# A change to a kernel

A Trainium2 kernel in raw Bass. Each change is traced through the code before it is run; then its result is given, and at the end why.

## The inputs

From the reference program:

~~~python
kernel_name = 'mk_seq_preln_d2_jaxref_r8_b31a83'
~~~

The reference program's inputs, by name, type and shape:

~~~text
L0_attn_x: float32 [16, 256, 128]
L0_attn_Wqkv: float32 [128, 384]
L0_attn_bqkv: float32 [384]
L0_attn_Wout: float32 [128, 128]
L0_attn_bout: float32 [128]
L0_ffn_wf: float32 [128, 128]
L0_ffn_uf: float32 [128, 128]
L0_ffn_bf: float32 [128]
L0_ffn_wi: float32 [128, 128]
L0_ffn_ui: float32 [128, 128]
L0_ffn_bi: float32 [128]
L0_ffn_wc: float32 [128, 128]
L0_ffn_uc: float32 [128, 128]
L0_ffn_bc: float32 [128]
L0_ffn_wo: float32 [128, 128]
L0_ffn_uo: float32 [128, 128]
L0_ffn_bo: float32 [128]
L0_ffn_in_c: float32 [128]
L1_attn_w_qkv: float32 [384, 128]
L1_attn_w_out: float32 [128, 128]
L1_ffn_Wr: float32 [128, 16]
L1_ffn_br: float32 [16]
L1_ffn_W1: float32 [16, 128, 256]
L1_ffn_b1: float32 [16, 256]
L1_ffn_W2: float32 [16, 256, 128]
L1_ffn_b2: float32 [16, 128]
~~~

## The kernel

This version passes the check below. Parts that the changes do not touch are left out, as marked.

~~~python
from contextlib import ExitStack
import concourse.bass as bass
from concourse import mybir
F32 = mybir.dt.float32
BF16 = mybir.dt.bfloat16
I32 = mybir.dt.int32
U32 = mybir.dt.uint32
ALU = mybir.AluOpType
ACT = mybir.ActivationFunctionType
AX = mybir.AxisListType
P = 128
B = 16
S = 256
D = 128
H = 16
HD = D // H
TT = S // P
EPS = 1e-5
NG = 4
SIDES = 2
SLOT = 16
WEIGHED_IN = {3: (0, 1), 5: (2, 3), 7: (4, 5)}
RING = 3
PARTS = 3
HALF = 2
ROWS = 64
MAX_ROW = ROWS - PARTS
# ... lines 28 to 33 stand in the diff
IDLE_AT_END = 10
IDLE_IN_FILL = {-1: 14}
TWO_ONES = 1.0 + 0x3F80 / 2 ** 23
class Signal:
    def __init__(self, nc, ctx, name, per=1):
        self.sem = ctx.enter_context(nc.semaphore(name))
        self.per = per
    def at(self, b, part=None):
        value = b * self.per + (self.per if part is None else part)
        assert not isinstance(value, int) or value > 0
        return value
    def due(self, b, part=None):
        value = b * self.per + (self.per if part is None else part)
        return not isinstance(value, int) or value > 0
def steady(eng, t):
    eng.nop(nofuse=True)
def both_tokens(X, b):
# ... lines 51 to 113 left out
def attention_and_recurrence(nc, ctx, t, out_dbg=None):
    def sb(name, shape, dt=F32):
        return ctx.enter_context(nc.sbuf_tensor(name, shape, dt))
    def sig(name, per=1):
        return Signal(nc, ctx, name, per)
    with ExitStack() as scope:
# ... lines 120 to 123 left out
        X, XN2T, state, carry = t["X"], t["XN2T"], t["state"], t["carry"]
# ... lines 125 to 129 left out
        gates_w, gates_u, gates_uh = tmp("gates_w", [P, 3, D]), tmp("gates_u", [P, 3, D]), tmp("gates_uh", [P, 3, D])
        gates_b, gates_bh = tmp("gates_b", [P, 3]), tmp("gates_bh", [P, 3])
# ... lines 132 to 140 left out
        QS = [tmp(f"QS_{r}", [P, H // HALF, S], BF16) for r in range(RING)]
        KS = [tmp(f"KS_{r}", [P, H // HALF, S], BF16) for r in range(RING)]
        V = [tmp(f"V_{r}", [P, TT, H, 32]) for r in range(RING)]
        negmax = [tmp(f"negmax_{r}", [P, TT, HALF, H // HALF]) for r in range(RING)]
# ... lines 145 to 147 left out
        probs = [tmp(f"probs_{r}", [P, HALF, 2, S]) for r in range(4)]
        OT = [tmp(f"OT_{r}", [P, SIDES, S]) for r in range(RING)]
# ... lines 150 to 154 left out
        xn2T = tmp("xn2T", [P, S])
        gate = tmp("gate", [P, 2, S])
        carried = tmp("carried", [P, 2, S])
        p_exp = psum("p_exp", 1024)
        p_small = psum("p_small", 1024)
        p_tok, p_cell = p_small[:, 0:512], p_small[:, 512:1024]
        p_max = psum("p_max", 1024)
        p_out = psum("p_out")
        p_misc = psum("p_misc")
        scratch = [nc.dram_tensor(f"scratch_{r}", [2, PRODUCTS, HD, H * S], BF16).ap() for r in range(RING)]
# ... lines 165 to 171 left out
        fill_set = [sig(f"stack_set{r}", 2) for r in range(RING)]
        stats_a, root_a, norm_a = sig("stats_a"), sig("root_a", ROOT_STEPS), sig("norm_a", 2)
        xnT_p, xnT_s = sig("xnT_p"), sig("xnT_s")
        qk_p, qk_s = sig("qk_p"), sig("qk_s", 2)
        v_p, v_s = sig("v_p"), sig("v_s")
        split = sig("split", 4)
        parts_out = sig("parts_out", 16 * 6)
        stack_in = sig("stack_in", 16 * 2 * HALF)
        max_p, max_s = sig("max_p", UNITS), sig("max_s", UNITS)
        msplit = sig("msplit", 4)
        maxT_p, maxT_s = sig("maxT_p"), sig("maxT_s")
        maxrow_out, maxrow_in = sig("maxrow_out", 16), sig("maxrow_in", 16 * HALF)
        score_p, prob_s, pv_p = sig("score_p", 8), sig("prob_s", 8), sig("pv_p", 8)
        OT_s = sig("OT_s", SIDES)
        xb_s = sig("xb_s")
        OQ_p, rz_s, on_s = sig("OQ_p"), sig("rz_s"), sig("on_s")
        onT_p, onT_s = sig("onT_p"), sig("onT_s")
# ... lines 189 to 195 stand in the diff
        LAST = B + 5
        PEEL = 6
        def pipeline(eng, iteration):
            rounds = (B - 2 - PEEL) // RING
            for n in range(-2, PEEL):
                iteration(n, n % RING)
            with eng.Fori(0, rounds, 1) as k:
                for c in range(RING):
                    iteration(k * RING + (PEEL + c), (PEEL + c) % RING)
            for n in range(PEEL + rounds * RING, LAST):
                iteration(n, n % RING)
        def active(n, lag):
            return not isinstance(n, int) or 0 <= n - lag < B
        def at(n, first):
            return isinstance(n, int) and n == first
        def load_bias(eng, dims):
            for d in dims:
                eng.dma_start(bqk[d * H:(d + 1) * H, :], t["bqk"].rearrange("(h v d) j -> d v h j", v=HALF, d=HD)[d]).then_inc(qk_w_in.sem, 16)
# ... lines 214 to 216 left out
        last_gates = [p_misc, p_max, p_out]
        block = scope.enter_context(nc.Block())
        @block.sync
        def _(sp):
# ... lines 221 to 227 left out
            def iteration(n, r):
# ... lines 229 to 231 left out
                def write_parts(b, q, step, pieces):
                    sp.wait_ge(split.sem, split.at(b, step))
                    to = scratch[q].rearrange("j s d (h t) -> j (d h) s t", t=S)
                    for side, i, lo, hi in pieces:
                        source = part[:, 1, i:i + hi - lo, :] if side else part[:, 0, i:i + 1, :].broadcast_to([P, hi - lo, S])
                        sp.dma_start(to[side][:, lo:hi, :], source).then_inc(parts_out.sem, 16)
# ... lines 238 to 242 left out
                if active(n, 1):
                    sp.wait_ge(maxT_s.sem, maxT_s.at(n - 1))
# ... lines 245 to 248 left out
                if active(n, 1):
# ... lines 250 to 252 left out
                    for u in range(HALF):
                        row = u * ROWS + MAX_ROW
                        sp.dma_start(QS[q][row:row + PARTS, :, :], max_rows[:, u * H // HALF:(u + 1) * H // HALF, :]).then_inc(maxrow_in.sem, 16)
                if active(n, -1):
# ... lines 257 to 262 left out
                    for side, stack in ((1, KS[q]), (0, QS[q])):
                        rows = scratch[q][side].rearrange("s d c -> (s d) c")
                        for u in range(HALF):
                            sp.dma_start(stack[u * ROWS:u * ROWS + PRODUCTS * HD, :, :], rows[:, u * H // HALF * S:(u + 1) * H // HALF * S])\
                                .then_inc(stack_in.sem, 16)
                if at(n, 1):
                    sp.dma_start(X[:, 20:2 * B, :].rearrange("p (b i) d -> p b (i d)", i=TT), xv[:, 10:B, :]).then_inc(x_in[0].sem, 16)
                    sp.dma_start(gates_w[:, :, :], t["gates_w"]).then_inc(w_in.sem, 16)
# ... lines 271 to 276 left out
        def _(pool):
            identity(pool, t)
            def setup():
                pool.memset(zeros[:, :], 0.0).then_inc(setup_done.sem, 1)
                pool.wait_ge(w_in.sem, w_in.at(0))
                pool.tensor_scalar(gates_uh[:, :, :], gates_u[:, :, :], 0.5, None, ALU.mult).then_inc(setup_done.sem, 1)
                pool.tensor_scalar(gates_bh[:, :], gates_b[:, :], 0.5, None, ALU.mult).then_inc(setup_done.sem, 1)
                pool.wait_ge(setup_done.sem, 3)
                pool.tensor_scalar(state[:, :], zeros[:, :], c_start[:, 0:1], 2.0, ALU.add, ALU.mult)\
# ... lines 286 to 293 left out
            def split_max(b, q):
                pool.wait_ge(max_s.sem, max_s.at(b))
# ... lines 296 to 298 left out
                full = negmax[q][:, :, :, :].rearrange("p i v h -> p i (v h)")
# ... lines 300 to 308 left out
            def iteration(n, r):
# ... lines 310 to 325 left out
                if active(n, 4):
                    b = n - 4
                    pool.wait_ge(xn2T_s.sem, xn2T_s.at(b))
                    steady(pool, t)
                    pool.tensor_copy(XN2T[:, b, :], xn2T[:, :]).then_inc(xn2T_k.sem, 1)
# ... lines 331 to 345 left out
                if active(n, 2):
                    b, q = n - 2, (r - 2) % RING
                    if x1_s.due(b - RING):
                        pool.wait_ge(x1_s.sem, x1_s.at(b - RING))
                    steady(pool, t)
                    pool.tensor_tensor(xb[q][:, :, :], X[:, bass.ds(2 * b, 2), :],
                                       bo[:, :].rearrange("p (o d) -> p o d", o=1).broadcast_to([P, TT, D]), ALU.add)\
                        .then_inc(xb_s.sem, 1)
                if active(n, 3):
                    b, q = n - 3, r
                    pool.wait_ge(stats_b.sem, stats_b.at(b))
                    if at(b, B - 1):
                        root_begun(t, pool, mv2[q][:, :, 2], root2[q], root_b, b)
                    else:
                        inverse_root(t, pool, mv2[q][:, :, 2], root2[q], root_b, b)
                        if xn2T_p.due(b - RING):
                            pool.wait_ge(xn2T_p.sem, xn2T_p.at(b - RING))
                        layer_norm(b, mv2[q], root2[q], xn2[q], root_b, norm_b)
            pipeline(pool, iteration)
        @block.vector
        def _(dve):
            def layer_stats(b, mv, st, prev_norm):
                if prev_norm.due(b - RING):
# ... lines 369 to 381 stand in the diff
                dve.tensor_copy(part[:, :, 0, :], qk[0][:, :, :]).then_inc(split.sem, 1)
                dve.wait_ge(split.sem, split.at(0, 1))
                dve.tensor_tensor(rest[:, :, :], qk[0][:, :, :], part[:, :, 0, :], ALU.subtract).then_inc(split.sem, 1)
                dve.wait_ge(split.sem, split.at(0, 2))
                dve.tensor_copy(part[:, :, 1, :], rest[:, :, :]).then_inc(split.sem, 1)
                dve.wait_ge(split.sem, split.at(0, 3))
                dve.tensor_tensor(part[:, :, 2, :], rest[:, :, :], part[:, :, 1, :], ALU.subtract).then_inc(split.sem, 1)
            def step_cell(b):
                dve.wait_ge(gc_s.sem, gc_s.at(b))
                if at(b, 0):
                    dve.wait_ge(setup_done.sem, 4)
                dve.wait_ge(gfi_s.sem, gfi_s.at(b))
                dve.scalar_tensor_tensor(out=carried[:, :, :], in0=gate[:, :, :], scalar=1.0, in1=carry[:, :, :], op0=ALU.add, op1=ALU.mult)\
                    .then_inc(cell.sem, 1)
                dve.wait_ge(cell.sem, cell.at(b, 1))
                dve.scalar_tensor_tensor(out=state[:, :], in0=carried[:, 0, :], scalar=0.5, in1=carried[:, 1, :], op0=ALU.mult, op1=ALU.add)\
                    .then_inc(cell.sem, 1)
            def quotient(b):
                dve.wait_ge(OQ_p.sem, OQ_p.at(b))
                if onT_p.due(b - 1):
                    dve.wait_ge(onT_p.sem, onT_p.at(b - 1))
                heads = p_tok.rearrange("p (i h c) -> p i h c", i=TT, c=SLOT)
                dve.reciprocal(rz[:, :, :], heads[:, :, :, HD]).then_inc(rz_s.sem, 1)
                dve.wait_ge(rz_s.sem, rz_s.at(b))
                dve.tensor_tensor(on[:, :, :].rearrange("p i (h d) -> p i h d", d=HD), heads[:, :, :, 0:HD],
                                  rz[:, :, :].rearrange("p i (h o) -> p i h o", o=1).broadcast_to([P, TT, H, HD]), ALU.mult)\
                    .then_inc(on_s.sem, 1)
            def iteration(n, r):
                for i in range(4):
                    if at(n, (-2, -1, 0, 2)[i]):
                        dve.wait_ge(x_in[i].sem, 16)
                if at(n, PEEL - 1):
                    dve.wait_ge(x_in[0].sem, 32)
# ... lines 415 to 426 stand in the diff
                        if isinstance(n, int) and n < RING:
                            dve.wait_ge(t["v_set"].sem, 2 * n + 2)
                        if at(n, 0):
                            dve.wait_ge(bv_in.sem, bv_in.at(0))
                        dve.tensor_tensor(V[r][:, :, :, SLOT:SLOT + HD], p_tok[:, 0:S].rearrange("p (i h d) -> p i h d", i=TT, d=HD),
                                          bv[:, :].rearrange("p (o h d) -> p o h d", o=1, d=HD).broadcast_to([P, TT, H, HD]), ALU.add)\
                            .then_inc(v_s.sem, 1)
                    if s == 4 and active(n, -2):
                        q = (r + 2) % RING
                        layer_stats(n + 2, mv1[q], stats_a, norm_a)
                        if at(n, -2):
                            dve.memset(QS[0][:, :, :].bitcast(F32), 0.0).then_inc(fill_set[0].sem, 1)
                            normalized_by_vector(dve, X, mv1[0], root1[0], xn1[0], root_a, norm_a, 0)
                        if at(n, -1):
                            first_split()
                    for q in range(RING):
                        if s == 5 and at(n, (-2, -1, -1)[q]):
                            if q:
                                dve.memset(QS[q][:, :, :].bitcast(F32), 0.0).then_inc(fill_set[q].sem, 1)
                            dve.memset(KS[q][:, :, :].bitcast(F32), TWO_ONES).then_inc(fill_set[q].sem, 1)
                            dve.memset(V[q][:, :, :, :], 0.0).then_inc(t["v_set"].sem, 1)
                            dve.wait_ge(t["v_set"].sem, 2 * q + 1)
                            dve.memset(V[q][:, :, :, SLOT + HD:SLOT + HD + 1], 1.0).then_inc(t["v_set"].sem, 1)
                    if s == 6 and active(n, 3):
                        b = n - 3
                        dve.wait_ge(proj_p.sem, proj_p.at(b))
# ... lines 453 to 459 stand in the diff
                        if at(b, B - 1):
                            dve.wait_ge(xn2T_p.sem, xn2T_p.at(b - RING))
                            normalized_by_vector(dve, X, mv2[r], root2[r], xn2[r], root_b, norm_b, b)
            pipeline(dve, iteration)
        @block.scalar
        def _(act):
            act.dma_start(Wqkv[:, :], t["Wqkv"]).then_inc(wqkv_in.sem, 16)
            load_bias(act, range(HD // 2))
            act.wait_ge(wqkv_in.sem, wqkv_in.at(0))
            for j in range(2):
                act.activation(Wqk[:, j, :].rearrange("p (d v h) -> p d v h", v=HALF, h=H // HALF),
                               Wqkv[:, j * D:(j + 1) * D].rearrange("p (h v d) -> p d v h", v=HALF, d=HD), ACT.Copy).then_inc(turned.sem, 1)
            def later_loads():
                act.dma_start(bo[:, :], t["bout"].partition_broadcast(P)).then_inc(w_in.sem, 16)
                act.dma_start(Wout[:, :], t["Wout"]).then_inc(w_in.sem, 16)
            def iteration(n, r):
                for s in range(8):
                    if active(n, 2):
                        b = n - 2
                        act.wait_ge(score_p.sem, score_p.at(b, s + 1))
                        if pv_p.due(b, s - 3):
# ... lines 481 to 487 stand in the diff
                            act.wait_ge(v_p.sem, v_p.at(b - RING))
# ... lines 489 to 494 stand in the diff
                        if split.due(b - RING):
                            act.wait_ge(split.sem, split.at(b - RING))
                        if at(b, 0):
                            act.wait_ge(qk_w_in.sem, qk_w_in.at(0))
                            act.wait_ge(bias_set.sem, 1)
                        for j, sc in enumerate((SCALE, 1.0)):
                            act.activation(qk[q][:, j, :], p_misc[:, j * S:(j + 1) * S], ACT.Identity,
                                           bias=(bqk_s if j == 0 else bqk)[:, j:j + 1], scale=sc).then_inc(qk_s.sem, 1)
                        if at(n, 0):
                            later_loads()
                        if at(n, 1):
                            act.dma_start(X[:, 8:20, :].rearrange("p (b i) d -> p b (i d)", i=TT), t["x_dram"].rearrange("(b p i) d -> p b (i d)", p=P, i=TT)[:, 4:10, :]).then_inc(x_in[3].sem, 16)
                    if s == 3 and active(n, 4):
                        b = n - 4
                        act.wait_ge(xn2T_p.sem, xn2T_p.at(b))
                        if gfi_p.due(b - 1):
                            act.wait_ge(xn2T_k.sem, xn2T_k.at(b - 1))
                            last = gfi_p if active(n, 3) else gc_p
                            act.wait_ge(last.sem, last.at(b - 1))
                        act.activation(xn2T[:, :], p_cell[:, 0:S], ACT.Copy).then_inc(xn2T_s.sem, 1)
                    if s == 4 and active(n, 3):
                        b = n - 3
                        act.wait_ge(onT_p.sem, onT_p.at(b))
                        if active(n, 1):
                            act.wait_ge(maxT_p.sem, maxT_p.at(n - 1))
                        if proj_p.due(b - 1):
                            act.wait_ge(proj_p.sem, proj_p.at(b - 1))
                        act.activation(onT[:, :], (p_misc if active(n, 2) else p_exp)[:, 0:S], ACT.Copy).then_inc(onT_s.sem, 1)
                    if s == 4 and active(n, 1):
                        b = n - 1
                        act.wait_ge(maxT_p.sem, maxT_p.at(b))
                        if maxrow_in.due(b - 1):
                            act.wait_ge(maxrow_in.sem, maxrow_in.at(b - 1))
                        act.activation(maxT[:, :], p_misc[0:PARTS * H, S:S + S // 2].bitcast(BF16), ACT.Copy).then_inc(maxT_s.sem, 1)
                    if s == 5 and active(n, 2):
                        copy_out(n - 2, (r - 2) % RING, 0)
                    if s == (5 if active(n, 2) else 7) and active(n, 4):
                        b = n - 4
                        act.wait_ge(gc_p.sem, gc_p.at(b))
# ... lines 534 to 550 stand in the diff
                    if OQ_p.due(b - RING):
                        act.wait_ge(OQ_p.sem, OQ_p.at(b - RING))
                act.activation(OT[q][:, side, :], p_out[:, 0:S], ACT.Copy).then_inc(OT_s.sem, 1)
            pipeline(act, iteration)
        @block.tensor
        def _(pe):
            def scores(b, q, s):
                g, kt = s // 2, s % 2
                if prob_s.due(b, s):
                    pe.wait_ge(prob_s.sem, prob_s.at(b, s))
                for w in range(2):
                    for v in range(HALF):
                        rows, h = slice(v * ROWS, (v + 1) * ROWS), 2 * g + w
                        mm = pe.matmul(p_exp[:, (2 * v + w) * S:(2 * v + w + 1) * S], KS[q][rows, h, kt * P:(kt + 1) * P], QS[q][rows, h, :],
                                       start=True, stop=True)
                mm.then_inc(score_p.sem, 1)
            def weigh(b, q, s):
                g, kt = s // 2, s % 2
                pe.wait_ge(prob_s.sem, prob_s.at(b, s + 1))
                if s == 0:
                    pe.wait_ge(v_s.sem, v_s.at(b))
                side, lane = g // 2, g % 2
                if s % 4 == 0:
                    if OT_s.due(b, side):
                        pe.wait_ge(OT_s.sem, OT_s.at(b, side))
                values = V[q][:, kt, :, :].rearrange("p h c -> p (h c)")
                for j in range(4):
                    first = (4 * g + j) * 32 + (1 - lane) * SLOT
# ... lines 579 to 600 stand in the diff
                    pe.wait_ge(qk_s.sem, qk_s.at(n))
                pe.wait_ge(norm_a.sem, norm_a.at(c))
                turn(p_misc, xn1[qc]).then_inc(xnT_p.sem, 1)
# ... lines 604 to 626 stand in the diff
                        first = i * S + side * P
                        turned_heads = p_tok[:, first:first + P].rearrange("p (l j c) -> p j l c", l=2, j=4)
                        mm = pe.transpose(turned_heads, OT[r][:, side, i * P:(i + 1) * P], ident[:, :])
# ... lines 630 to 638 stand in the diff
                    pe.wait_ge(qk_s.sem, qk_s.at(n + 1))
                elif not active(n, 2):
                    pe.wait_ge(prob_s.sem, prob_s.at(B - 1))
                else:
                    pe.wait_ge(gfi_s.sem, gfi_s.at(n - 5))
                pe.wait_ge(on_s.sem, on_s.at(n - 3))
                turn(p_misc if active(n, 2) else p_exp, on).then_inc(onT_p.sem, 1)
            def turn_max(n):
                if not active(n, 3):
                    pe.wait_ge(qk_s.sem, qk_s.at(n + 1))
                if at(n, 1):
                    pe.wait_ge(consts.sem, t["n_consts"])
                pe.wait_ge(msplit.sem, msplit.at(n - 1))
                steady(pe, t)
                for i in range(TT):
                    mm = pe.transpose(p_misc[0:PARTS * H, S + i * P // 2:S + (i + 1) * P // 2].bitcast(BF16),
# ... lines 655 to 660 stand in the diff
                for i in range(TT):
                    mm = pe.matmul(p_tok[:, i * P:(i + 1) * P], onT[:, i * P:(i + 1) * P], Wout[:, :], start=True, stop=True)
                mm.then_inc(proj_p.sem, 1)
            def candidate(n, bank):
                b = n - 4
                if cell.due(b - 1):
                    pe.wait_ge(cell.sem, cell.at(b - 1))
                else:
                    pe.wait_ge(setup_done.sem, 4)
                if active(n, 2):
                    pe.wait_ge(xn2T_s.sem, xn2T_s.at(b))
                else:
# ... lines 673 to 691 stand in the diff
                for j in range(3):
                    pe.matmul(last_gates[j][:, 0:S], gates_w[:, j, :], xn2T[:, :], start=True, stop=False)
                pe.wait_ge(cell.sem, cell.at(b - 1))
                for j in range(3):
                    pe.matmul(last_gates[j][:, 0:S], gates_uh[:, j, :], state[:, :], start=False, stop=True).then_inc((gc_p if j == 2 else gfi_p).sem, 1)
                for _ in range(IDLE_AT_END):
# ... lines 698 to 715 stand in the diff
                        turn_max(n)
                    if active(n, 2) and active(n, 4):
                        candidate(n, p_cell)
                    if active(n, 3) and not active(n, 2):
                        project_out(n, r)
                elif s == 6:
# ... lines 722 to 732 stand in the diff
            def iteration(n, r):
                if at(n, -1):
                    pe.wait_ge(consts.sem, 1)
                for _ in range(IDLE_IN_FILL.get(n, 0) if isinstance(n, int) else 0):
                    pe.matmul(p_exp[:, 0:P], ident[:, :], ident[:, :], start=True, stop=True)
                for s in range(8):
                    if active(n, 2):
                        if s == 0:
                            pe.wait_ge(maxrow_in.sem, maxrow_in.at(n - 2))
# ... lines 742 to 749 stand in the diff
                        if u == 0:
# ... lines 751 to 757 stand in the diff
                    for u in WEIGHED_IN.get(s, ()) if active(n, 2) else ():
                        weigh(n - 2, (r - 2) % RING, u)
                    if s % 2 == 0:
                        whole_array(n, r, s)
            pipeline(pe, iteration)
E = 16
HID = 256
TOP = 2
TOKENS = B * S
REGION = TOKENS + P
TILES = 80
MOST_TILES = (TOP * TOKENS + E * (P - 1)) // P
ROW = D + 2
NOWHERE = 4 * TOKENS
PAIR = 2
STORED = 3
Z2 = 3 * D
# ... lines 775 to 786 left out
def linear_attention_and_routing(nc, ctx, t):
    def sig(name, per=1):
        return Signal(nc, ctx, name, per)
    with ExitStack() as scope:
# ... lines 791 to 794 left out
        X, XN2T, state, ident = t["X"], t["XN2T"], t["state"], t["ident"]
# ... lines 796 to 854 left out
        def active(n, lag):
            return not isinstance(n, int) or 0 <= n - lag < B
        def at(n, first):
            return isinstance(n, int) and n == first
# ... lines 859 to 981 left out
        def _(dve):
            def root_step(m, step):
# ... lines 984 to 989 left out
                else:
# ... lines 991 to 993 left out
                    elif step == 2:
# ... lines 995 to 1159 left out
        def _(act):
            def iteration(n, r):
                if active(n, 6):
# ... lines 1163 to 1167 left out
                    for i in range(TT):
                        act.activation(pay[b % STORED][:, :, i, 0:D], X[:, bass.ds(2 * b + i, 1), :].broadcast_to([P, TOP, D]), ACT.Identity,
                                       bias=root[b + 3][:, 2, TT + i:TT + i + 1], scale=root[b + 3][:, 0, TT + i:TT + i + 1]).then_inc(nm4.sem, 1)
                if active(n, 1):
# ... lines 1172 to 1175 left out
                    act.activation(hT[b % PAIR][:, :], p_h[:, 0:S], ACT.Tanh, bias=w["bo"][:, 0:1]).then_inc(h_s.sem, 1)
# ... lines 1177 to 1198 left out
                if active(n, 2):
# ... lines 1200 to 1204 left out
                    for i in range(TT):
                        act.activation(xn3[b % PAIR][:, i, :], X[:, 2 * b + i, :], ACT.Identity, bias=root[b][:, 2, i:i + 1],
                                       scale=root[b][:, 0, i:i + 1]).then_inc(nm3.sem, 1)
                if active(n, 6):
# ... lines 1209 to 1212 left out
                    for i in range(TT):
                        act.activation(odds[:, 1, i:i + 1], best[:, i, 0:1], ACT.Exp, bias=best[:, i, 1:2], scale=-1.0).then_inc(odds_s.sem, 1)
# ... lines 1215 to 1238 left out
        def _(pe):
            if t["cell"].due(B - 1):
                pe.wait_ge(t["cell"].sem, t["cell"].at(B - 1))
            pe.wait_ge(w["loaded"].sem, w["loaded"].at(0))
            def turn(dst, src):
                for i in range(TT):
                    mm = pe.transpose(dst[:, i * P:(i + 1) * P], src[:, i, 0:P], ident[:, :])
                return mm
            def iteration(n, r):
                if active(n, 5):
# ... lines 1249 to 1252 left out
                    for i in range(TT):
                        mm = pe.matmul(p_u[:, i * P:(i + 1) * P], on3T[:, i * P:(i + 1) * P], w["Wout2"][:, :], start=True, stop=True)
                    mm.then_inc(u_p.sem, 1)
# ... lines 1256 to 1281 left out
                if active(n, 4):
# ... lines 1283 to 1287 left out
                    for i in range(TT):
                        mm = pe.matmul(p_kvo[:, 0:D + H], feat[b % PAIR][:, i, D:2 * D], KVones[b % PAIR][:, i, :], start=(i == 0), stop=(i == 1))
                    mm.then_inc(kv_p.sem, 1)
# ... lines 1291 to 1301 left out
                if active(n, 6):
# ... lines 1303 to 1306 left out
                    for i in range(TT):
                        mm = pe.matmul(p_r[:, i * E:(i + 1) * E], xn4T[:, i * P:(i + 1) * P], w["Wr"][:, :], start=True, stop=True)
                    mm.then_inc(lg_p.sem, 1)
                if active(n, 4):
# ... lines 1311 to 1313 left out
                    for i in range(TT):
                        mm = pe.matmul(p_kvo[:, i * S:i * S + D + H], qfT[:, i * P:(i + 1) * P], KVm[:, :], start=True, stop=True)
                    mm.then_inc(o_p.sem, 1)
                if active(n, 0):
# ... lines 1318 to 1323 left out
                    pe.matmul(p_h[:, 0:S], uoh[:, :], state[:, :], start=False, stop=True).then_inc(z_p.sem, 1)
                if active(n, 4):
# ... lines 1326 to 1329 left out
                    elif onT3_s.due(b - 1):
                        pe.wait_ge(onT3_s.sem, onT3_s.at(b - 1))
                    turn(p_tb, on3).then_inc(onT3_p.sem, 1)
                if active(n, 2):
# ... lines 1334 to 1337 left out
                    elif x3T_s.due(b - 1):
# ... lines 1339 to 1353 left out
def experts(nc, ctx, scope, t, banks, before):
    def sig(name, per=1):
        return Signal(nc, ctx, name, per)
# ... lines 1357 to 1363 left out
    rows = [tmp(f"rows{r}", [P, 2, ROW]) for r in range(R3)]
# ... lines 1365 to 1407 left out
    def expert_pool(pool):
        def step(i, k, r):
            if i is None:
                return
            for h in range(tiles_of(i)):
# ... lines 1413 to 1415 left out
                pool.indirect_dma_start(out=back, out_offset=bass.IndirectOffsetOnAxis(ap=rows[r][:, h, D + 1:ROW].bitcast(U32), axis=0), in_=y[r][:, h, :],
                                        in_offset=None, bounds_check=TOP * TOKENS - 1, oob_is_err=False).then_inc(yout[r].sem, 16)
        pipeline(pool, step)
    def expert_sp(sp):
        sp.wait_ge(table.sem, 1)
        def step(i, k, r):
# ... lines 1422 to 1433 left out
            for h in range(tiles_of(i)):
                at = nc.s_assert_within((word >> PLACE_BITS * h) & ((1 << PLACE_BITS) - 1), 0, E * STRIDE,
                                        skip_runtime_bounds_check_because="plan_tiles clamps every place to E * STRIDE") * P
                sp.dma_start(rows[r][:, h, :], disp[bass.ds(at, P), :]).then_inc(rows_first.sem if isinstance(i, int) and i + h == 0 else rows_in[r].sem, 16)
# ... lines 1438 to 1448 left out
    def expert_dve(dve):
# ... lines 1450 to 1455 left out
        def step(i, k, r):
            if i is not None:
# ... lines 1458 to 1460 left out
                for h in range(tiles_of(i)):
                    theirs = w["expert"][:, bass.ds(es[h], 1), :].rearrange("p o c -> p (o c)").bitcast(I32)
                    done = dve.tensor_scalar(own[r][:, h, :].bitcast(I32), theirs, every_bit[:, 0:1], None, ALU.bitwise_and)
                done.then_inc(w_s.sem, 2)
            for j, q, _ in behind(i, k, r, 3):
                for h in range(2) if parted(j) else ():
                    dve.wait_ge(y_p.sem, y_p.at(j, h + 1))
                    dve.tensor_scalar(y[q][:, h, :], p_y[2 * j + h][:, 0:D], rows[q][:, h, D:D + 1], None, ALU.mult).then_inc(y_s.sem, 1)
            for j, q, kq in behind(i, k, r, 4):
# ... lines 1470 to 1475 left out
                dve.tensor_tensor(y[q][:, 0:n, :], p_y[q % 4][:, 0:n * D].rearrange("p (h d) -> p h d", h=n),
                                  rows[q][:, 0:n, D:D + 1].broadcast_to([P, n, D]), ALU.mult).then_inc(y_s.sem, 2)
# ... lines 1478 to 1495 left out
    def expert_act(act):
# ... lines 1497 to 1499 left out
        def gelued(j, q, h):
# ... lines 1501 to 1503 left out
            for c in range(2):
                done = act.activation(hid[q][:, h, c, :], p_hid[h][:, c * P:(c + 1) * P], ACT.Gelu, bias=own[q][:, h, HID + c:HID + c + 1])
            done.then_inc(hid_s.sem, 1)
# ... lines 1507 to 1512 left out
        def hidden(i, k, r):
            for j, q, _ in behind(i, k, r, 1):
# ... lines 1515 to 1518 left out
                for h in range(tiles_of(j)):
                    for c in range(2):
                        done = act.activation(hid[q][:, h, c, :], p_hid[q % 2][:, (2 * h + c) * P:(2 * h + c + 1) * P], ACT.Gelu,
                                              bias=own[q][:, h, HID + c:HID + c + 1])
                done.then_inc(hid_s.sem, 2)
        def step(i, k, r):
# ... lines 1525 to 1533 left out
            elif isinstance(i, int) and i == PARTED:
# ... lines 1535 to 1540 left out
    def expert_pe(pe):
# ... lines 1542 to 1546 left out
        def turn_of(r, h, dst):
            return pe.transpose(dst, rows[r][:, h, 0:D], ident[:, :])
        def hidden_of(q, h, c, dst):
            return pe.matmul(dst, own[q][:, h, c * P:(c + 1) * P], xT[q][:, h * P:(h + 1) * P], start=True, stop=True)
        def outputs_of(q, h, dst):
            pe.matmul(dst, w["ones16"][:, :], own_b2[q][:, h, :], start=True, stop=False)
            for c in range(2):
                first = HID + 2 + c * D
                mm = pe.matmul(dst, hid[q][:, h, c, :], own[q][:, h, first:first + D], start=False, stop=(c == 1))
            return mm
        def turn_first(i, h):
            if i + h == 0:
                pe.wait_ge(rows_first.sem, rows_first.at(0))
            elif h == 0 or i == 0:
# ... lines 1561 to 1564 left out
        def hidden_first(j, h):
# ... lines 1566 to 1570 left out
            for c in range(2):
                mm = hidden_of(j, h, c, p_hid[h][:, c * P:(c + 1) * P])
            mm.then_inc(hid_p.sem, 1)
# ... lines 1574 to 1576 left out
        def turn(i, k, r):
            if i is not None:
                pe.wait_ge(rows_in[r].sem, rows_in[r].at(k, 16 * (tiles_of(i) if r else 1)))
                pe.wait_ge(x_s.sem, banks_of(x_s, i))
                for h in range(tiles_of(i)):
                    mm = turn_of(r, h, p_x[r % 2][:, h * P:(h + 1) * P])
                mm.then_inc(x_p.sem, 2)
        def hidden(i, k, r):
            for j, q, _ in behind(i, k, r, 1):
# ... lines 1586 to 1588 left out
                for h in range(tiles_of(j)):
                    for c in range(2):
                        mm = hidden_of(q, h, c, p_hid[q % 2][:, (2 * h + c) * P:(2 * h + c + 1) * P])
                mm.then_inc(hid_p.sem, 2)
        def outputs(i, k, r):
            for j, q, _ in behind(i, k, r, 2):
                pe.wait_ge(y_s.sem, y_s.at(1, j - 1) if isinstance(j, int) and j < 2 * PARTED else y_s.at(j - 4, 2) if not isinstance(j, int) or j > 5 else y_s.at(1))
                pe.wait_ge(hid_s.sem, hid_s.at(j))
                for h in range(tiles_of(j)):
                    mm = outputs_of(q, h, p_y[q % 4][:, h * D:(h + 1) * D])
                mm.then_inc(y_p.sem, 2)
        def first(i, k, r):
# ... lines 1601 to 1611 left out
            elif i == 2:
                turn(i, k, r)
                outputs_first(1, 0)
            elif i == 3:
# ... lines 1616 to 1618 left out
            elif i == 4:
# ... lines 1620 to 1631 left out
def program(nc, x, Wqkv, bqk, bv, Wout, bout, gates_w, gates_u, gates_b, in_c, wo, uo, bo, Wqkv2, Wout2, Wr, br, W1, W2, b2, cosf, sinf, out):
    with ExitStack() as ctx:
        def sb(name, shape, dt=F32):
            return ctx.enter_context(nc.sbuf_tensor(name, shape, dt))
        t = dict(x_dram=x, Wqkv=Wqkv, bqk=bqk, bv=bv, Wout=Wout, bout=bout, gates_w=gates_w, gates_u=gates_u, gates_b=gates_b,
                 in_c=in_c, out=out)
        t["X"], t["XN2T"], t["state"] = sb("X", [P, 2 * B, D]), sb("XN2T", [P, B, S]), sb("carry", [P, 2, S])
        t["carry"] = carry = t["state"]
        t["state"] = carry[:, 0, :]
# ... lines 1641 to 1647 left out
                           before=sb("before", [P, P], BF16), ones16=sb("ones16", [P, P], BF16), iota_e=sb("iota_e", [P, E]),
# ... lines 1649 to 1660 left out
        w.update(expert=sb("expert", [P, E, EXPERT_ROW]), b_all=sb("b_all", [E, D]),
                 fill=sb("fill", [P, BLANK, ROW]))
# ... lines 1663 to 1666 left out
def kernel(**inputs):
# ... lines 1668 to 1679 left out
    laid = {
# ... lines 1681 to 1683 left out
        "gates_w": np.stack([ffn("wf").T, ffn("wi").T, ffn("wc").T], 1),
# ... lines 1685 to 1705 left out
~~~

## The check

Each version is built for the chip and then run in the instruction-level simulator with its race detector on. The run must end, and the outputs must be finite and agree with the reference within bounds. A version can fail by a data race, a semaphore race, a deadlock, NaN or inf, wrong values, a read of memory that it has not written, or a refusal by the build. The simulator fills memory that was never written with NaN and refuses most reads of bytes that still belong to an earlier tile. The race detector takes semaphore waits and drains, with what follows from them, as order. Queue order serves between TensorE's matmuls and transposes, except in the row-tile case below; on another engine it does not order a compute instruction's write after an earlier compute instruction's read, whatever the distance. It also counts as data races, when nothing orders them, two engines on one PSUM bank and 32-partition quadrant, reads included; two matmuls from different row tiles of one tiling mode into one bank and quadrant; and two Pool instructions in which different Q7 cores both read or both write the same 16 partitions, the cores being counted from each operand's start partition. A wait on an engine's compute instruction covers its earlier compute instructions. Most reads of SBUF or PSUM bytes last written under another tensor's name are refused, padding included.

## Change 1, to the kernel above

~~~diff
--- before.py
+++ after.py
@@ -28,6 +28,8 @@
 PRODUCTS = 6
 SCALE = HD ** -0.5
 UNITS = 8
+IN_SMALL = 1
+CELL = 1
 AHEAD = 5
 ROOT_STEPS = 6
 IDLE_FOR_LAST = 5
@@ -189,7 +191,7 @@
         proj_p, x1_s = sig("proj_p"), sig("x1_s")
         stats_b, root_b, norm_b = sig("stats_b"), sig("root_b", ROOT_STEPS), sig("norm_b", 2)
         xn2T_p, xn2T_s, xn2T_k = sig("xn2T_p"), sig("xn2T_s"), sig("xn2T_k")
-        gfi_p, gfi_s = sig("gfi_p"), sig("gfi_s", 2)
+        gfi_p, gfi_s = sig("gfi_p", 2), sig("gfi_s", 2)
         gc_p, gc_s = sig("gc_p"), sig("gc_s")
         cell = sig("cell", 2)
         t["cell"] = cell
@@ -369,13 +371,13 @@
                     dve.wait_ge(prev_norm.sem, prev_norm.at(b - RING))
                 steady(dve, t)
                 dve.bn_stats(mv[:, :, :], both_tokens(X, b)).then_inc(st.sem, 1)
-            def row_max(b, q, u):
+            def row_max(b, q, u, bank):
                 i, hp = u // 4, u % 4
                 dve.wait_ge(max_p.sem, max_p.at(b, u + 1))
                 if u == 0:
                     if msplit.due(b - RING):
                         dve.wait_ge(msplit.sem, msplit.at(b - RING))
-                dve.tensor_reduce(negmax[q][:, i, :, 2 * hp:2 * hp + 2], p_max[:, :].rearrange("p (v w k) -> p v w k", v=HALF, k=S),
+                dve.tensor_reduce(negmax[q][:, i, :, 2 * hp:2 * hp + 2], bank[:, :].rearrange("p (v w k) -> p v w k", v=HALF, k=S),
                                   AX.X, ALU.max, negate=True).then_inc(max_s.sem, 1)
             def first_split():
                 dve.wait_ge(qk_s.sem, qk_s.at(0))
@@ -415,12 +417,12 @@
                 for s in range(8):
                     b, q, u, on_now = unit_of(n, r, s)
                     if on_now:
-                        row_max(b, q, u)
-                    if s == 0 and active(n, 5):
+                        row_max(b, q, u, p_small if s == IN_SMALL else p_max)
+                    if s == (CELL if active(n, 2) else 0) and active(n, 5):
                         step_cell(n - 5)
                     if s == 2 and active(n, 3):
                         quotient(n - 3)
-                    if s == 1 and active(n, 0):
+                    if s == 4 and active(n, 0):
                         dve.wait_ge(v_p.sem, v_p.at(n))
                         if pv_p.due(n - RING):
                             dve.wait_ge(pv_p.sem, pv_p.at(n - RING))
@@ -453,7 +455,7 @@
                         dve.wait_ge(xb_s.sem, xb_s.at(b))
                         dve.tensor_tensor(X[:, bass.ds(2 * b, 2), :], p_tok[:, 0:S].rearrange("p (i d) -> p i d", i=TT), xb[r][:, :, :], ALU.add)\
                             .then_inc(x1_s.sem, 1)
-                    if s == 7 and active(n, 3):
+                    if s == 6 and active(n, 3):
                         b = n - 3
                         dve.wait_ge(x1_s.sem, x1_s.at(b))
                         layer_stats(b, mv2[r], stats_b, norm_b)
@@ -481,7 +483,7 @@
                             act.wait_ge(pv_p.sem, pv_p.at(b, s - 3))
                         act.activation(probs[s % 4][:, :, :, :].rearrange("p v w q -> p (v w q)"), p_exp[:, :], ACT.Exp)\
                             .then_inc(prob_s.sem, 1)
-                    if s == 0 and active(n, -1):
+                    if s == 1 and active(n, -1):
                         b, q = n + 1, (r + 1) % RING
                         act.wait_ge(xnT_p.sem, xnT_p.at(b))
                         if v_p.due(b - RING):
@@ -489,6 +491,8 @@
                         act.activation(xn1T[q][:, :], p_misc[:, 0:S], ACT.Copy).then_inc(xnT_s.sem, 1)
                     if s == 1 and active(n, 3):
                         copy_out(n - 3, r, 1)
+                    if s == 1 and active(n, 5) and active(n, 3):
+                        half_gate(n - 5, 1)
                     if s == 2 and active(n, -1):
                         b, q = n + 1, (r + 1) % RING
                         act.wait_ge(qk_p.sem, qk_p.at(b))
@@ -534,17 +538,16 @@
                         if cell.due(b - 1):
                             act.wait_ge(cell.sem, cell.at(b - 1))
                         act.activation(carry[:, 1, :], (p_cell if active(n, 2) else p_out)[:, 0:S], ACT.Tanh, bias=gates_b[:, 2:3]).then_inc(gc_s.sem, 1)
-                    if s == (7 if active(n, 2) else 5) and active(n, 4):
-                        b = n - 4
-                        act.wait_ge(gfi_p.sem, gfi_p.at(b))
-                        if cell.due(b - 1):
-                            act.wait_ge(cell.sem, cell.at(b - 1))
-                        for j in range(2):
-                            if at(b, B - 1) and j:
-                                act.wait_ge(gfi_p.sem, gfi_p.at(b) + 1)
-                            source = last_gates[j][:, 0:S] if at(b, B - 1) else p_misc[:, j * S:(j + 1) * S]
-                            act.activation(gate[:, j, :], source, ACT.Tanh, bias=gates_bh[:, j:j + 1], scale=0.5)\
-                                .then_inc(gfi_s.sem, 1)
+                    if s == (6 if active(n, 2) else 5) and active(n, 4):
+                        half_gate(n - 4, 0)
+                    if s == 5 and active(n, 4) and not active(n, 2):
+                        half_gate(n - 4, 1)
+            def half_gate(b, j):
+                act.wait_ge(gfi_p.sem, gfi_p.at(b, j + 1))
+                if cell.due(b - 1):
+                    act.wait_ge(cell.sem, cell.at(b - 1))
+                source = last_gates[j][:, 0:S] if at(b, B - 1) else p_misc[:, j * S:(j + 1) * S]
+                act.activation(gate[:, j, :], source, ACT.Tanh, bias=gates_bh[:, j:j + 1], scale=0.5).then_inc(gfi_s.sem, 1)
             def copy_out(b, q, side):
                 act.wait_ge(pv_p.sem, pv_p.at(b, 4 * side + 4))
                 if side == 0:
@@ -579,22 +582,34 @@
                     mm = pe.matmul(p_out[32 * j:32 * j + 32, 0:S], values[:, first:first + 32], probs[s % 4][:, j % HALF, j // HALF, :],
                                    start=(s % 4 == 0), stop=(s % 4 == 3))
                 mm.then_inc(pv_p.sem, 1)
-            def maxima(b, q, u):
+            def maxima(b, q, u, bank):
                 i, hp = u // 4, u % 4
                 for w in range(2):
                     for v in range(HALF):
                         rows, h = slice(v * ROWS, v * ROWS + MAX_ROW), 2 * hp + w
-                        mm = pe.matmul(p_max[:, (2 * v + w) * S:(2 * v + w + 1) * S], QS[q][rows, h, i * P:(i + 1) * P], KS[q][rows, h, :],
+                        mm = pe.matmul(bank[:, (2 * v + w) * S:(2 * v + w + 1) * S], QS[q][rows, h, i * P:(i + 1) * P], KS[q][rows, h, :],
                                        start=True, stop=True)
                 mm.then_inc(max_p.sem, 1)
             def turn(dst, src):
                 for i in range(TT):
                     mm = pe.transpose(dst[:, i * P:(i + 1) * P], src[:, i, :], ident[:, :])
                 return mm
+            def bank_free(n, s, b, u):
+                if s == IN_SMALL:
+                    if active(n, 4):
+                        pe.wait_ge(x1_s.sem, x1_s.at(n - 4))
+                    else:
+                        pe.wait_ge(v_s.sem, v_s.at(n - 1))
+                    if active(n, 5):
+                        pe.wait_ge(gc_s.sem, gc_s.at(n - 5))
+                else:
+                    done = u - 1 if s == IN_SMALL + 1 else u
+                    if max_s.due(b, done):
+                        pe.wait_ge(max_s.sem, max_s.at(b, done))
             def turn_xn1(n, r):
                 c, qc = n + 1, (r + 1) % RING
                 if active(n, 5):
-                    pe.wait_ge(gfi_s.sem, gfi_s.at(n - 5))
+                    pe.wait_ge(gfi_s.sem, gfi_s.at(n - 5, 1))
                 elif active(n, 2):
                     pe.wait_ge(maxT_s.sem, maxT_s.at(n - 2))
                 elif active(n, 0):
@@ -604,23 +619,27 @@
             def project_qk(n, r):
                 c, qc = n + 1, (r + 1) % RING
                 pe.wait_ge(xnT_s.sem, xnT_s.at(c))
+                if active(n, 5):
+                    pe.wait_ge(gfi_s.sem, gfi_s.at(n - 5))
                 if at(c, 0):
                     pe.wait_ge(turned.sem, turned.at(0))
                 for j in range(2):
                     mm = pe.matmul(p_misc[:, j * S:(j + 1) * S], Wqk[:, j, :], xn1T[qc][:, :], start=True, stop=True)
                 mm.then_inc(qk_p.sem, 1)
             def project_v(n, r):
-                if active(n, 4):
-                    pe.wait_ge(x1_s.sem, x1_s.at(n - 4))
+                if active(n, 3):
+                    pe.wait_ge(on_s.sem, on_s.at(n - 3))
+                elif active(n, 1):
+                    pe.wait_ge(max_s.sem, max_s.at(n - 1, 7))
                 for i in range(TT):
                     mm = pe.matmul(p_tok[:, i * P:(i + 1) * P], xn1T[r][:, i * P:(i + 1) * P], Wqkv[:, 2 * D:3 * D], start=True, stop=True)
                 mm.then_inc(v_p.sem, 1)
             def turn_heads(n, r):
                 b = n - 3
                 pe.wait_ge(OT_s.sem, OT_s.at(b))
-                if active(n, 0):
-                    pe.wait_ge(v_s.sem, v_s.at(n))
-                elif active(n, 4):
+                if active(n, 1):
+                    pe.wait_ge(max_s.sem, max_s.at(n - 1, 7))
+                else:
                     pe.wait_ge(x1_s.sem, x1_s.at(n - 4))
                 for i in range(TT):
                     for side in range(SIDES):
@@ -630,9 +649,9 @@
                 mm.then_inc(OQ_p.sem, 1)
             def turn_xn2(n, r):
                 b = n - 4
-                pe.wait_ge(norm_b.sem, norm_b.at(b))
                 if gc_s.due(b - 1):
                     pe.wait_ge(gc_s.sem, gc_s.at(b - 1))
+                pe.wait_ge(norm_b.sem, norm_b.at(b))
                 turn(p_cell, xn2[(r - 4) % RING]).then_inc(xn2T_p.sem, 1)
             def turn_on(n, r):
                 if active(n, -1):
@@ -655,6 +674,8 @@
                                       maxpart[:, i, :, :].rearrange("p k h -> p (k h)"), ident16[:, :])
                 mm.then_inc(maxT_p.sem, 1)
             def project_out(n, r):
+                if active(n, 0):
+                    pe.wait_ge(v_s.sem, v_s.at(n))
                 pe.wait_ge(onT_s.sem, onT_s.at(n - 3))
                 if at(n, 3):
                     pe.wait_ge(w_in.sem, w_in.at(0))
@@ -673,19 +694,24 @@
                     pe.wait_ge(OT_s.sem, OT_s.at(B - 1))
                 pe.matmul(bank[:, 0:S], gates_w[:, 2, :], xn2T[:, :], start=True, stop=False)
                 pe.matmul(bank[:, 0:S], gates_uh[:, 2, :], state[:, :], start=False, stop=True).then_inc(gc_p.sem, 1)
+            def forget(n):
+                if active(n, 1):
+                    pe.wait_ge(maxT_s.sem, maxT_s.at(n - 1))
+                else:
+                    pe.wait_ge(onT_s.sem, onT_s.at(n - 3))
+                pe.matmul(p_misc[:, 0:S], gates_w[:, 0, :], xn2T[:, :], start=True, stop=False)
+                pe.matmul(p_misc[:, 0:S], gates_uh[:, 0, :], state[:, :], start=False, stop=True).then_inc(gfi_p.sem, 1)
+            def admit(n):
+                pe.wait_ge(gfi_s.sem, gfi_s.at(n - 5, 1))
+                pe.matmul(p_misc[:, S:2 * S], gates_w[:, 1, :], xn2T[:, :], start=True, stop=False)
+                pe.matmul(p_misc[:, S:2 * S], gates_uh[:, 1, :], state[:, :], start=False, stop=True).then_inc(gfi_p.sem, 1)
             def two_gates(n):
                 b = n - 4
-                if active(n, 1):
-                    pe.wait_ge(maxT_s.sem, maxT_s.at(n - 1))
-                elif active(n, 2):
-                    pe.wait_ge(onT_s.sem, onT_s.at(n - 3))
-                else:
-                    pe.wait_ge(xn2T_s.sem, xn2T_s.at(b))
-                    pe.wait_ge(cell.sem, cell.at(b - 1))
+                pe.wait_ge(xn2T_s.sem, xn2T_s.at(b))
+                pe.wait_ge(cell.sem, cell.at(b - 1))
                 for j in range(2):
                     pe.matmul(p_misc[:, j * S:(j + 1) * S], gates_w[:, j, :], xn2T[:, :], start=True, stop=False)
-                    mm = pe.matmul(p_misc[:, j * S:(j + 1) * S], gates_uh[:, j, :], state[:, :], start=False, stop=True)
-                mm.then_inc(gfi_p.sem, 1)
+                    pe.matmul(p_misc[:, j * S:(j + 1) * S], gates_uh[:, j, :], state[:, :], start=False, stop=True).then_inc(gfi_p.sem, 1)
             def gates_of_last(b):
                 pe.wait_ge(xn2T_s.sem, xn2T_s.at(b))
                 pe.wait_ge(gc_s.sem, gc_s.at(b - 1))
@@ -698,18 +724,20 @@
                     pe.matmul(p_exp[:, 512:512 + P], ident[:, :], ident[:, :], start=True, stop=True)
             def whole_array(n, r, s):
                 if s == 0:
+                    if active(n, 5) and active(n, 3):
+                        admit(n)
                     if active(n, -1):
                         turn_xn1(n, r)
-                    if active(n, 0):
-                        project_v(n, r)
                 elif s == 2:
+                    if active(n, 3):
+                        turn_heads(n, r)
                     if active(n, -1):
                         project_qk(n, r)
-                    if active(n, 3):
-                        turn_heads(n, r)
                     if active(n, 4):
                         turn_xn2(n, r)
                 elif s == 4:
+                    if active(n, 0):
+                        project_v(n, r)
                     if active(n, 3):
                         turn_on(n, r)
                     if active(n, 1):
@@ -722,11 +750,12 @@
                     if at(n - 4, B - 1):
                         gates_of_last(n - 4)
                         return
+                    if active(n, 4) and active(n, 2):
+                        forget(n)
                     if active(n, 3) and active(n, 2):
                         project_out(n, r)
-                    if active(n, 4):
+                    if active(n, 4) and not active(n, 2):
                         two_gates(n)
-                    if active(n, 4) and not active(n, 2):
                         candidate(n, p_out)
                         for _ in range(IDLE_FOR_LAST):
                             pe.matmul(p_exp[:, 512:512 + P], ident[:, :], ident[:, :], start=True, stop=True)
@@ -742,8 +771,7 @@
                         scores(n - 2, (r - 2) % RING, s)
                     b, q, u, on_now = unit_of(n, r, s)
                     if on_now:
-                        if max_s.due(b, u):
-                            pe.wait_ge(max_s.sem, max_s.at(b, u))
+                        bank_free(n, s, b, u)
                         if at(b, 0) and u == 0:
                             for _ in range(IDLE_IN_FILL[-1]):
                                 pe.matmul(p_exp[:, 0:P], ident[:, :], ident[:, :], start=True, stop=True)
@@ -751,7 +779,7 @@
                             pe.wait_ge(stack_in.sem, stack_in.at(b))
                             if isinstance(n, int) and n < RING:
                                 pe.wait_ge(fill_set[q].sem, fill_set[q].at(0))
-                        maxima(b, q, u)
+                        maxima(b, q, u, p_small if s == IN_SMALL else p_max)
                     if s == 1 and active(n, 3):
                         weigh(n - 3, r, 6)
                         weigh(n - 3, r, 7)
~~~

### Trace

1. Hunks in order.
- Constants `IN_SMALL = 1`, `CELL = 1`.
- `gfi_p` goes from 1 to 2 counts per batch.
- `row_max` takes a bank argument. At s=1 that is `p_small` (the banks of `p_tok` and `p_cell`).
- DVE: `step_cell` moves to s=1 (s=0 when n-2 is inactive), the V add to s=4, `layer_stats` of side 2 to s=6.
- ACT: the `xn1T` copy moves to s=1. The gate activations are split into `half_gate(b, j)`, both reading `p_misc`.
- PE: `maxima` takes a bank, and `bank_free` is new.
- PE waits change in `turn_xn1`, `project_qk`, `project_v`, `turn_heads` and `project_out`. The two waits of `turn_xn2` swap places.
- `forget` (s=6) and `admit` (next s=0) are new. `two_gates` now increments `gfi_p` once per gate.
- `whole_array` is reordered.

2. Unit numbering. `unit_of` is left out. With `AHEAD = 5` and `UNITS = 8`, and with users waiting `max_s.at(n - 1, 7)`, s=0,1,2 carry units 5,6,7 of batch n-1 and s=3..7 carry units 0..4 of batch n. At s=2, `done = u - 1` is 6, which means unit 5 (the last user of `p_max`) has been read. At s=0, `done` is 5, so unit 4 has been read. At s=3, `done` is 0 and the value is 8b, the whole previous batch. `p_max` reuse is ordered.

3. Is `p_small` free for the maxima at s=1? For n=1..3 the wait is `v_s.at(n - 1)`, the V add at s=4 of n-1. From n=4 it is `x1_s.at(n - 4)`, the last DVE read of `p_tok` in n-1. The `p_cell` half has `gc_s.at(n - 5)` from n=5, and `p_cell` has no user before `turn_xn2` at n=4. After the maxima, `turn_heads` waits `max_s.at(n - 1, 7)` for n=3..16, and `turn_xn2` stands behind it on PE. For n=1,2 `project_v` carries that wait. At n=10 the `p_tok` order is maxima, heads, V (behind `on_s.at(7)`), `project_out` (behind `v_s.at(10)`). At n=16,17 there is no V, and `onT_s` follows `on_s`. These banks are handed over in order.

4. Steady state of `p_misc`, taken at n=10. `forget` at s=6 waits `maxT_s.at(9)` and writes columns 0:256 for b=6. ACT `half_gate(6, 0)` waits `gfi_p` = 13. The next PE write to that bank is `admit` at n=11, which waits `gfi_s.at(6, 1)` = 13, so ACT has finished. `turn_xn1` then writes columns 0:256 right behind `admit`. Could it meet ACT reading columns 256:512? In ACT's s=1 the `xn1T` copy comes first and waits `xnT_p.at(12)`, incremented by the last transpose of `turn_xn1`. `half_gate(6, 1)` follows it. `project_qk` then waits the full `gfi_s.at(6)` = 14 and `xnT_s`. The bank is never shared here.

5. For n=15..17 `turn_xn1` is absent. The next PE write to `p_misc` is `turn_on`, with `gfi_s.at(n - 5)`. That is ordered too.

6. Gate data. `admit` reads `xn2T` and `state` of the previous iteration's batch. ACT overwrites `xn2T` at s=3 only after `gfi_p.at(b - 1)`, now the value 2(b-1)+2, which includes `admit`. DVE writes `state` after `gfi_s.at(b)`, itself behind `gfi_p.at(b, 2)`. `forget` has no wait on `xn2T_s` or `cell`. `candidate` at s=4 of the same iteration waits `cell`, and for active(n, 2) also `xn2T_s`, which supplies both.

7. Deadlock in the new order? At n=10, PE s=1 needs `x1_s.at(6)` and `gc_s.at(5)`, both from n=9. DVE s=1 waits the maxima, then `gfi_s.at(5)`. ACT s=1 needs `xnT_p` (PE s=0) and `pv_p` (PE s=1). `candidate` at s=4 needs `cell.at(5)` from DVE s=1. No cycle appears. At n=18, DVE s=0 waits `gfi_s.at(13)`, which ACT gives at s=1 after `copy_out(15, r, 1)`. That one needs the last weighings at PE s=1, which do not wait for DVE's `step_cell`.

8. Tail, n=18, b=14. active(18, 4) and active(18, 3) hold, active(18, 2) fails, and 14 is not B-1, so s=6 calls `two_gates(18)`. It waits `xn2T_s.at(14)` and `cell.at(13)`. It then issues:
- j=0: two matmuls into `p_misc[:, 0:256]`, the second with `.then_inc(gfi_p.sem, 1)`, so `gfi_p` becomes 2·14+1 = 29.
- j=1: two matmuls into `p_misc[:, 256:512]`, so `gfi_p` becomes 30.

Nothing stands between j=0 and j=1. The old text had one `mm.then_inc(gfi_p.sem, 1)` after both.

9. ACT at n=18, s=5: `half_gate(14, 0)` waits `gfi_p.at(14, 1)` = 28+1 = 29 and `cell.at(13)`. The source is `p_misc[:, 0:256]`, since b is not B-1. Does an earlier ACT wait imply the j=1 matmuls? At s=3 ACT waits `xn2T_p.at(14)`, `xn2T_k.at(13)` and `gfi_p.at(13)` = 28. At s=4 it waits `onT_p.at(15)` and `proj_p.at(14)`. All of these precede `two_gates`. The wait for 30 sits in `half_gate(14, 1)`, after the read. So ACT may read columns 0:256 while PE writes columns 256:512.

10. Is that one bank? The PSUM names are `p_exp`, `p_small` and `p_max` at 1024 fp32 (two banks each), plus `p_out` and `p_misc`. Six banks leave two, one each, so `p_misc` is 512 fp32 = 2 KiB, one bank. Both accesses span all 128 partitions. The Trainium skill's page "PSUM — Partial Sum Buffer" says that a TensorE write and a ScalarE read on one bank and quadrant collide even at disjoint columns. The check counts that as a data race.

11. n=19, b=15, takes `gates_of_last`. Its gates lie in `p_misc`, `p_max` and `p_out`, separate banks, so the per-gate wait is harmless there. Counts agree: increments at j=0 and j=1 give 31 and 32.

12. Weighing. Steady state holds: `admit` waits for the first half gate, and ACT passes `xnT_p` before it reads the second. The n=18 iteration always runs, and no wait orders the j=1 matmuls of `two_gates` against ACT's read of gate 0 in the same bank. No deadlock, stale count or unwritten read was found earlier. The forecast is a PSUM bank conflict on `p_misc`, reported as a data race.

Verdict before the run: it fails with a data race (chance of passing: 5 in 100).

### Result

The version failed with a data race.

~~~text
PsumBankConflict: PSUM bank conflict (core 0): Activation READ(p_misc) and the earlier PE WRITE(p_misc) both use PSUM bank 7, partitions 0-31, and nothing orders them: the earlier instruction is PE instruction #1938 and engine Activation is only synchronized with PE instructions through #1936.
Prior Instruction I-5633 :  PE Matmult out=[dt.float32@p_misc_set+256:[[512, 128], [1, 256]]] in=[dt.float32@carry_set:[[512, 128], [1, 256]], dt.float32@gates_uh_set+128:[[384, 128], [1, 128]]] start_tensor_calc=False stop_tensor_calc=True tile_size=(128, 128) tile_position=(0, 0)  update:S[gfi_p]++1
Current Instruction I-3220 : ACT Activation wait:S[cell]>=28 out=[dt.float32@gate_set:[[512, 128], [1, 256]]] in=[dt.float32@p_misc_set:[[512, 128], [1, 256]], dt.float32@gates_bh_set:[[3, 128], [1, 1]], 0.5, 0] func=ActivationFunctionType.Tanh  update:S[gfi_s]++1
~~~

## Trying a fix

Step 9 found it. PE #1938 is the j=1 recurrent matmul of `two_gates(18)`; ACT, holding `gfi_p` 29 and `cell` 28, knows PE only through #1936. For batch B - 2 alone, `half_gate` must wait for 30; the last batch keeps its separate banks and per-gate waits.

~~~diff
--- before.py
+++ after.py
@@ -544,5 +544,5 @@
                         half_gate(n - 4, 1)
             def half_gate(b, j):
-                act.wait_ge(gfi_p.sem, gfi_p.at(b, j + 1))
+                act.wait_ge(gfi_p.sem, gfi_p.at(b, 2 if at(b, B - 2) else j + 1))
                 if cell.due(b - 1):
                     act.wait_ge(cell.sem, cell.at(b - 1))
~~~

Batch 14 is the only one whose gates come from `two_gates`, and both its half gates now wait for 30, behind all four matmuls. PE issues these without needing ACT's answer, so no cycle arises, and no count changes. `gates_of_last` waits `gc_s.at(14)`, which ACT gives after both reads. The remaining risk is a fault of iterations 18 or 19 hidden by this one; none is visible in the printed lines. Chance of passing: 88 in 100.

The patched version passed the check.

The run confirms that waiting for 30 at batch 14 removes the conflict and bares no other fault in the check; the patched version was not run on a chip. The patch cures the fault. It gives up only the overlap of gate 0's `Tanh` with the j=1 matmuls in iteration 18. "Must wait for 30" is too strong: a wait for `gfi_s.at(b, 1)` between the two gates in `two_gates` would also order them.

## Why change 1 failed

The deciding rule is the check's: two engines on one PSUM bank and quadrant must be ordered, whatever the columns. Before the change, the one `gfi_p` increment after both gates held ACT back.

A chip could be harmed too, where the two accesses overlap in time (not run). The Trainium skill's PSUM page measured this pairing, disjoint columns included: error 1004 and mostly wrong data for the reader.

The trace in hindsight. Steps 8 to 10 decided it, and they hold. Recounted: `gfi_p.at(13)` = 28, `cell.at(13)` = 28, 13 and 14 for batch 6, 31 and 32 for batch 15, all as stated. Step 1 is too wide where it has both half gates reading `p_misc`: for the last batch gate 1 reads `last_gates[1]`, which is `p_max`, in keeping with step 11.

Step 2 rested on the left-out `unit_of`, inferred from the constants and the printed waits. Step 10 inferred the size of `p_misc` from the eight-bank total, and the message's bank 7 fits that. The patched version has the same handovers of `p_small` and the same `forget`/`admit` path, so the doubts of steps 3, 4 and 7 are settled for the check. The trace named no second fault, and the run of the patched version showed none.

To carry over. When one semaphore increment after several matmuls is split into one per matmul group, check on every path, the pipeline's tail included, whether the reader, now released earlier, may run while PE still writes the same PSUM bank and quadrant, even at other columns.
